# Splitting the interleaved first-layernorm row work on the vector engine into two halves per chunk step of the last head group

A Trainium2 kernel in raw Bass, reviewed for correctness before it was run.

## The reference

~~~python
import numpy as np
import jax
import jax.numpy as jnp
def _softmax(x, axis=-1):
    return jax.nn.softmax(x, axis=axis)
def _gelu(x):
    return jax.nn.gelu(x, approximate=True)
def _silu(x):
    return jax.nn.silu(x)
def _sigmoid(x):
    return jax.nn.sigmoid(x)
def _layernorm(x, axis=-1, eps=1e-05):
    m = jnp.mean(x, axis=axis, keepdims=True)
    v = jnp.var(x, axis=axis, keepdims=True)
    return (x - m) / jnp.sqrt(v + eps)
def _scatter_add(tgt, idx, src, axis=0):
    return tgt.at[idx].add(src)
def _segment_sum(src, seg, n):
    return jax.ops.segment_sum(src, seg, n)
kernel_name = 'mk_seq_postln_d1_jaxref_r4_fd8ac3'
def setup_inputs(seed: int=0):
    np.random.seed(seed)
    _w = jnp.asarray
    def _L0_attn_setup():
        import jax, jax.numpy as jnp
        import numpy as np
        B, T, D = (1, 512, 512)
        H, DK, DV, M = (16, 64, 128, 64)
        KEY_DIM, VALUE_DIM = (H * DK, H * DV)
        EPS = 1e-05
        CLAMP_MIN, CLAMP_MAX = (-32.0, 32.0)
        XAVIER_GAIN = 2.0 ** (-2.5)
        def _chunk_abc(q, k, v, s):
            scale = q.shape[-1] ** (-0.5)
            z = jax.lax.cumlogsumexp(s, axis=2)
            g = jnp.exp(jnp.concatenate([z[:, :, :1], z[:, :, :-1]], axis=2) - z)
            p = jnp.exp(s - z)
            tfirst = lambda x: jnp.moveaxis(x, 2, 0)
            qT, kT, vT, pT, gT = map(tfirst, (q * scale, k, v, p, g))
            b, h = (q.shape[0], q.shape[1])
            hk0 = jnp.zeros((b, h, q.shape[-1], s.shape[-1]), q.dtype)
            def step_k(hk, x):
                q_t, k_t, p_t, g_t = x
                hk = hk * g_t[:, :, None, :] + k_t[..., None] * p_t[:, :, None, :]
                return (hk, jnp.einsum('bhk,bhkm->bhm', q_t, hk))
            _, okT = jax.lax.scan(step_k, hk0, (qT, kT, pT, gT))
            pvT = jax.nn.softmax(okT, axis=-1)
            hv0 = jnp.zeros((b, h, s.shape[-1], v.shape[-1]), q.dtype)
            def step_v(hv, x):
                pv_t, v_t, p_t, g_t = x
                hv = hv * g_t[..., None] + p_t[..., None] * v_t[:, :, None, :]
                return (hv, jnp.einsum('bhm,bhmv->bhv', pv_t, hv))
            _, ovT = jax.lax.scan(step_v, hv0, (pvT, vT, pT, gT))
            return jnp.moveaxis(ovT, 0, 2)
        key = jax.random.key(seed)
        ks = jax.random.split(key, 8)
        def w(k, fan_in, fan_out):
            std = XAVIER_GAIN * np.sqrt(2.0 / (fan_in + fan_out))
            return jax.random.normal(k, (fan_in, fan_out), jnp.float32) * std
        return {'hidden_states': jax.random.normal(ks[0], (B, T, D), jnp.float32), 'Wq': w(ks[1], D, KEY_DIM), 'Wk': w(ks[2], D, KEY_DIM), 'Wv': w(ks[3], D, VALUE_DIM), 'Wg': w(ks[4], D, VALUE_DIM), 'Ws': w(ks[5], D, H * M), 'Wo': w(ks[6], VALUE_DIM, D), 'g_norm_weight': jnp.ones((DV,), jnp.float32)}
    _L0_attn_in = _L0_attn_setup()
    def _L0_ffn_setup():
        import jax, jax.numpy as jnp
        import numpy as np
        B, S, D, H = (4, 512, 512, 2048)
        def fwht(x):
            orig_shape = x.shape
            n = orig_shape[-1]
            x = x.reshape(-1, n)
            h = 1
            while h < n:
                xb = x.reshape(-1, n // (2 * h), 2, h)
                a = xb[:, :, 0, :]
                b = xb[:, :, 1, :]
                x = jnp.stack([a + b, a - b], axis=2).reshape(-1, n)
                h *= 2
            scale = jnp.asarray(1.0 / np.sqrt(n), dtype=x.dtype)
            return (x * scale).reshape(orig_shape)
        key = jax.random.key(seed)
        kx, k1, k2, k3 = jax.random.split(key, 4)
        x = jax.random.normal(kx, (B, S, D), dtype=jnp.float32)
        W1 = jax.random.normal(k1, (H, D), dtype=jnp.float32) * (1.0 / np.sqrt(D))
        W2 = jax.random.normal(k2, (D, H), dtype=jnp.float32) * (1.0 / np.sqrt(H))
        W3 = jax.random.normal(k3, (H, D), dtype=jnp.float32) * (1.0 / np.sqrt(D))
        return {'x': x, 'W1': W1, 'W2': W2, 'W3': W3}
    _L0_ffn_in = _L0_ffn_setup()
    _d = {'L0_attn_hidden_states': _L0_attn_in['hidden_states'], 'L0_attn_Wq': _L0_attn_in['Wq'], 'L0_attn_Wk': _L0_attn_in['Wk'], 'L0_attn_Wv': _L0_attn_in['Wv'], 'L0_attn_Wg': _L0_attn_in['Wg'], 'L0_attn_Ws': _L0_attn_in['Ws'], 'L0_attn_Wo': _L0_attn_in['Wo'], 'L0_attn_g_norm_weight': _L0_attn_in['g_norm_weight'], 'L0_ffn_W1': _L0_ffn_in['W1'], 'L0_ffn_W2': _L0_ffn_in['W2'], 'L0_ffn_W3': _L0_ffn_in['W3']}
    _x0 = _d['L0_attn_hidden_states']
    _d['L0_attn_hidden_states'] = jax.random.normal(jax.random.fold_in(jax.random.key(seed), 1), (2, 2048, 512), dtype=_x0.dtype)
    del _x0
    return _d
def reference(L0_attn_hidden_states, L0_attn_Wq, L0_attn_Wk, L0_attn_Wv, L0_attn_Wg, L0_attn_Ws, L0_attn_Wo, L0_attn_g_norm_weight, L0_ffn_W1, L0_ffn_W2, L0_ffn_W3):
    def _L0_attn_ref(hidden_states, Wq, Wk, Wv, Wg, Ws, Wo, g_norm_weight):
        import jax, jax.numpy as jnp
        import numpy as np
        B, T, D = (1, 512, 512)
        H, DK, DV, M = (16, 64, 128, 64)
        KEY_DIM, VALUE_DIM = (H * DK, H * DV)
        EPS = 1e-05
        CLAMP_MIN, CLAMP_MAX = (-32.0, 32.0)
        XAVIER_GAIN = 2.0 ** (-2.5)
        def _chunk_abc(q, k, v, s):
            scale = q.shape[-1] ** (-0.5)
            z = jax.lax.cumlogsumexp(s, axis=2)
            g = jnp.exp(jnp.concatenate([z[:, :, :1], z[:, :, :-1]], axis=2) - z)
            p = jnp.exp(s - z)
            tfirst = lambda x: jnp.moveaxis(x, 2, 0)
            qT, kT, vT, pT, gT = map(tfirst, (q * scale, k, v, p, g))
            b, h = (q.shape[0], q.shape[1])
            hk0 = jnp.zeros((b, h, q.shape[-1], s.shape[-1]), q.dtype)
            def step_k(hk, x):
                q_t, k_t, p_t, g_t = x
                hk = hk * g_t[:, :, None, :] + k_t[..., None] * p_t[:, :, None, :]
                return (hk, jnp.einsum('bhk,bhkm->bhm', q_t, hk))
            _, okT = jax.lax.scan(step_k, hk0, (qT, kT, pT, gT))
            pvT = jax.nn.softmax(okT, axis=-1)
            hv0 = jnp.zeros((b, h, s.shape[-1], v.shape[-1]), q.dtype)
            def step_v(hv, x):
                pv_t, v_t, p_t, g_t = x
                hv = hv * g_t[..., None] + p_t[..., None] * v_t[:, :, None, :]
                return (hv, jnp.einsum('bhm,bhmv->bhv', pv_t, hv))
            _, ovT = jax.lax.scan(step_v, hv0, (pvT, vT, pT, gT))
            return jnp.moveaxis(ovT, 0, 2)
        b, t, _ = hidden_states.shape
        to_heads = lambda x, d: jnp.transpose(x.reshape(b, t, H, d), (0, 2, 1, 3))
        q = to_heads(hidden_states @ Wq, DK)
        k = to_heads(hidden_states @ Wk, DK)
        v = to_heads(hidden_states @ Wv, DV)
        s = jnp.clip(to_heads(hidden_states @ Ws, M), CLAMP_MIN, CLAMP_MAX)
        o = jnp.transpose(_chunk_abc(q, k, v, s), (0, 2, 1, 3))
        g = (hidden_states @ Wg).reshape(b, t, H, DV)
        o = o * jax.lax.rsqrt(jnp.mean(jnp.square(o), axis=-1, keepdims=True) + EPS) * g_norm_weight
        o = o * (g * jax.nn.sigmoid(g))
        return o.reshape(b, t, VALUE_DIM) @ Wo
    def _L0_ffn_ref(x, W1, W2, W3):
        import jax, jax.numpy as jnp
        import numpy as np
        B, S, D, H = (4, 512, 512, 2048)
        def fwht(x):
            orig_shape = x.shape
            n = orig_shape[-1]
            x = x.reshape(-1, n)
            h = 1
            while h < n:
                xb = x.reshape(-1, n // (2 * h), 2, h)
                a = xb[:, :, 0, :]
                b = xb[:, :, 1, :]
                x = jnp.stack([a + b, a - b], axis=2).reshape(-1, n)
                h *= 2
            scale = jnp.asarray(1.0 / np.sqrt(n), dtype=x.dtype)
            return (x * scale).reshape(orig_shape)
        up_gate = jnp.einsum('bsd,hd->bsh', x, W1)
        up_lin = jnp.einsum('bsd,hd->bsh', x, W3)
        hidden = jax.nn.silu(up_gate) * up_lin
        hidden = fwht(hidden)
        out = jnp.einsum('bsh,dh->bsd', hidden, W2)
        return out
    x = L0_attn_hidden_states
    x = _layernorm(x + _L0_attn_ref(x, L0_attn_Wq, L0_attn_Wk, L0_attn_Wv, L0_attn_Wg, L0_attn_Ws, L0_attn_Wo, L0_attn_g_norm_weight), axis=-1)
    x = _layernorm(x + _L0_ffn_ref(x, L0_ffn_W1, L0_ffn_W2, L0_ffn_W3), axis=-1)
    return x
_drawn_inputs = setup_inputs
def setup_inputs(seed=0):
    import zlib
    import numpy as np
    out = dict(_drawn_inputs(seed))
    spreads = {'L0_attn_g_norm_weight': (1.0, 0.6)}
    factors = {'L0_attn_Wq': 8.0,
     'L0_attn_Wk': 8.0,
     'L0_attn_Wv': 5.125,
     'L0_attn_Wg': 5.15,
     'L0_attn_Ws': 8.0,
     'L0_attn_Wo': 5.149}
    for name, (base, spread) in spreads.items():
        noise = np.random.default_rng([zlib.crc32(name.encode()), seed]).standard_normal(out[name].shape)
        drawn = base * np.exp(spread * noise) if base else spread * noise
        out[name] = jnp.asarray(drawn.astype(out[name].dtype))
    for name, factor in factors.items():
        out[name] = (out[name] * factor).astype(out[name].dtype)
    return out
~~~

## The kernel before

This version passed the check below.

Parts that the change does not touch are left out, as marked.

~~~python
from contextlib import ExitStack
import numpy as np
import concourse.bass as bass
from concourse import mybir
ALU = mybir.AluOpType
ACT = mybir.ActivationFunctionType
AX_X = mybir.AxisListType.X
F32 = mybir.dt.float32
F32R = mybir.dt.float32r
P = 128
B, T, D = 2, 2048, 512
H, DK, DV, M = 16, 64, 128, 64
FF = 2048
EPS = 1e-5
CLAMP = 32.0
KT = D // P
HG = 4
NG = H // HG
PAIRS = HG // 2
ST = 2 * P
NB = T // ST
NCH = B * T // P
NST = B * T // ST
QC, KC, SC = 0, HG * DK, 2 * HG * DK
QKS = SC + HG * M
QKS_W = range(0, KT * QKS // 512)
V_W = range(QKS_W.stop, QKS_W.stop + KT)
G_W = range(V_W.stop, V_W.stop + KT)
O_W = range(G_W.stop, G_W.stop + HG)
PROJ_TILES, W_TILES = G_W.stop, O_W.stop
W_RING = 3
HT = 4
NHG = FF // (HT * P)
TT = 4
NFS = B * T // (TT * P)
NTILE = B * T // P
RING = 4
ONE = 1
def split_product(pe, out, terms):
    last = None
    for n, ((a_hi, a_lo), (b_hi, b_lo)) in enumerate(terms):
        pe.matmul(out, a_hi, b_hi, start=(n == 0), stop=False)
        pe.matmul(out, a_hi, b_lo, start=False, stop=False)
        last = pe.matmul(out, a_lo, b_hi, start=False, stop=(n == len(terms) - 1))
    return last
NEWTON = 1 + 3 * 3
def rsqrt(dve, x, y, a, step, base):
# ... lines 48 to 56 left out
def hadamard_of_w2(nc, consts, w2t, w2f):
    A = FF // P
    scale = float(np.float32(1.0 / np.sqrt(FF))) * 0.5
    NS = 4
    STEPS = (1, 2, 4, 8)
    with ExitStack() as ctx:
        sb = lambda n, s, d=F32: ctx.enter_context(nc.sbuf_tensor(n, s, d))
        sem = lambda n: ctx.enter_context(nc.semaphore(n))
# ... lines 65 to 67 left out
        bank = [ctx.enter_context(nc.psum_tensor(f"hbank{j}", [P, 4, P], F32)) for j in range(4)]
# ... lines 69 to 89 left out
        def _(dve):
            n = 0
            for s in range(NS):
                dve.wait_ge(slice_in[s % 2], 16 * (s // 2 + 1))
                for j, h in enumerate(STEPS):
                    if j:
                        dve.wait_ge(fly_done, n)
# ... lines 97 to 123 left out
def attention(nc, consts, x_tok, xt, wt, wo, gw, yacc, ln):
    with ExitStack() as ctx:
        sb = lambda n, s, d=F32: ctx.enter_context(nc.sbuf_tensor(n, s, d))
        ps = lambda n, s: ctx.enter_context(nc.psum_tensor(n, s, F32))
        sem = lambda n: ctx.enter_context(nc.semaphore(n))
# ... lines 129 to 264 left out
        def _(act):
            act.wait_ge(cst_in, 32)
            def x_high(g, i, b):
                for half in range(2):
                    act.wait_ge(x_staged[half], super_(g, i, b) * 16)
                    act.activation(x_hi[b][:, half * 2:half * 2 + 2, :].rearrange("p k t -> p (k t)"),
                                   x_stage[half][:, :], ACT.Copy).then_inc(x_hi_ready, 1)
            def w_high(g, *tiles):
                for w in tiles:
                    act.wait_ge(w_staged[w % W_RING], (W_TILES // W_RING * g + (w // W_RING + 1)) * 16)
                    if w in O_W:
                        act.activation(parts(w)[0], w_stage[w % W_RING][:, :], ACT.Copy, scale=gwc[:, 0:1])\
                            .then_inc(w_hi_ready, 1)
                    else:
                        act.activation(parts(w)[0], w_stage[w % W_RING][:, :], ACT.Copy).then_inc(w_hi_ready, 1)
            def exp_s(g, i, b):
                act.wait_ge(clipped, super_(g, i, b))
                act.activation(eT[b][:, :, :], eT[b][:, :, :], ACT.Exp).then_inc(e_ready, 1)
            def q_copy(g, i, b):
                act.wait_ge(q_done, super_(g, i, b))
                act.activation(qT[b][:, :, :], bk_g[:, :].rearrange("p (a t) -> p a t", a=PAIRS), ACT.Copy)\
                    .then_inc(q_ready, 1)
            def k_copy(g, i, b):
                act.wait_ge(k_done, super_(g, i, b))
                act.activation(kT[b][:, :, :], bk_v[:, :].rearrange("p (a t) -> p a t", a=PAIRS), ACT.Copy)\
                    .then_inc(k_ready, 1)
            def square_o(g, i, r):
                act.wait_ge(ov_done, chunk(g, i, r))
                act.activation(ow[:, :, :], bk_ov[:, :, :], ACT.Square).then_inc(sq_ready, 1)
            def o_high(g, i, r):
                act.wait_ge(oT_done, chunk(g, i, r))
                act.activation(oT_hi[:, :], bk_t[:, :], ACT.Copy).then_inc(oT_hi_ready, 1)
            w_high(0, *QKS_W)
            x_high(0, 0, 0)
            w_high(0, *V_W)
            exp_s(0, 0, 0)
            w_high(0, *G_W[:2])
            q_copy(0, 0, 0)
            k_copy(0, 0, 0)
            def one_step(g, i):
                start, end, last = is_at(i, 0), is_at(i, NB - 1), is_at(g, NG - 1)
                for r in range(4):
                    b = r // 2
                    n = chunk(g, i, r)
                    nxt = (i, 1) if r < 2 else (i + 1, 0)
                    more = not (end and last and r >= 2)
                    reload = end and r >= 2 and not last
                    if not (start and is_at(g, 0) and r < 2):
                        o_high(g, i, r - 2)
                    if start and r == 2:
                        if not is_at(g, 0):
                            act.wait_ge(y_done, ONE + NCH * g)
                        w_high(g, *O_W[:2])
                    if not (start and is_at(g, 0) and r == 0):
                        square_o(g, i, r - 1)
                    if start and r == 2:
                        w_high(g, *O_W[2:])
                    if reload and r == 2:
                        w_high(g + 1, *QKS_W[:2])
                    if r % 2 == 0 and more:
                        act.wait_ge(g_done, ONE + n - 1)
                        x_high(g, *nxt)
                    if reload and r == 2:
                        w_high(g + 1, QKS_W[2])
                    if start and r == 0:
                        w_high(g, *G_W[2:])
                    act.wait_ge(ke_done, n)
                    act.activation(ke[:, :, :, :], bk_t[:, :].rearrange("p (a c t) -> p a c t", a=2, c=2),
                                   ACT.Copy).then_inc(ke_ready, 1)
                    if reload and r == 2:
                        w_high(g + 1, QKS_W[3])
                    act.wait_ge(rz_done, n)
                    act.activation(rz[:, :, :], bk_u[:, 0:HG * M].rearrange("p (h m) -> p h m", h=HG),
                                   ACT.Copy).then_inc(rz_ready, 1)
                    if reload and r == 2:
                        w_high(g + 1, QKS_W[4])
                    act.wait_ge(v_done, n)
                    act.activation(v_tok[:, :, :], bk_v[:, :].rearrange("p (h v) -> p h v", h=HG),
                                   ACT.Copy).then_inc(v_ready, 1)
                    if reload and r == 2:
                        w_high(g + 1, QKS_W[5])
                    act.wait_ge(sub_ready, n)
                    act.activation(sm[:, :, :], sm[:, :, :], ACT.Exp, scale=DK ** -0.5).then_inc(exp_ready, 1)
                    if reload and r == 3:
                        w_high(g + 1, *V_W[:2])
                    act.wait_ge(g_done, ONE + n)
                    act.wait_ge(ow_ready, ONE + HG * (n - 1))
                    act.activation(gate[:, :], bk_g[:, :], ACT.Tanh, scale=0.5).then_inc(tanh_ready, 1)
                    if reload and r == 3:
                        w_high(g + 1, *V_W[2:])
                    act.wait_ge(pvT_done, n)
                    act.activation(pvT[:, :, :], bk_ok[:, 256:512].rearrange("p (a t) -> p a t", a=PAIRS),
                                   ACT.Copy).then_inc(pvT_ready, 1)
                    if reload and r == 3:
                        w_high(g + 1, *G_W[:2])
                    if more:
                        if r % 2 == 0:
                            exp_s(g, *nxt)
                        else:
                            q_copy(g, *nxt)
                            k_copy(g, *nxt)
            every_step(act, one_step)
            o_high(NG - 1, NB - 1, 2)
            square_o(NG - 1, NB - 1, 3)
            o_high(NG - 1, NB - 1, 3)
        @block.vector
        def _(dve):
            dve.wait_ge(cst_in, 32)
            dve.wait_ge(x_in, 64)
            def clip_s(g, i, b):
                dve.wait_ge(s_done, super_(g, i, b))
                dve.tensor_scalar(eT[b][:, :, :], bk_g[:, :].rearrange("p (a t) -> p a t", a=PAIRS),
                                  CLAMP, -CLAMP, ALU.min, ALU.max).then_inc(clipped, 1)
            def scan_e(g, i, b):
                dve.wait_ge(e_ready, super_(g, i, b))
                for a in range(PAIRS):
                    dve.tensor_tensor_scan(zT[b][:, a, :], eT[b][:, a, :], eT[b][:, a, :], carry[b][:, a:a + 1],
                                           ALU.add, ALU.max).then_inc(scanned, 1)
                dve.wait_ge(scanned, 2 * super_(g, i, b))
                dve.tensor_copy(carry[b][:, :], zT[b][:, :, ST - 1]).then_inc(carried, 1)
            def invert_z(g, i, b):
                dve.wait_ge(carried, super_(g, i, b))
                dve.reciprocal(zT[b][:, :, :], zT[b][:, :, :]).then_inc(z_ready, 1)
            def update_hv(g, i, r):
                b = r % 4 // 2
                dve.wait_ge(hv_done, chunk(g, i, r))
                upd = bk_u[:, :].rearrange("p (a c) -> p a c", a=PAIRS)
                for e in range(2):
                    rows, cols = slice(64 * e, 64 * e + 64), slice(DV * e, DV * e + DV)
                    dve.tensor_tensor(hv[b][rows, :, cols], hv[b][rows, :, cols], upd[rows, :, cols], ALU.add)\
                        .then_inc(hv_ready, 1)
            def update_hk(g, i, r):
                b = r // 2
                dve.wait_ge(hk_done, chunk(g, i, r))
                upd = bk_u[:, 256:512].rearrange("p (a c) -> p a c", a=PAIRS)
                for e in range(2):
                    rows, cols = slice(64 * e, 64 * e + 64), slice(M * e, M * e + M)
                    dve.tensor_tensor(hk[b][rows, :, cols], hk[b][rows, :, cols], upd[rows, :, cols], ALU.add)\
                        .then_inc(hk_ready, 1)
            def factor_o(g, i, r):
                n = chunk(g, i, r)
                dve.wait_ge(sq_ready, n)
                dve.tensor_reduce(ssq[:, :], ow[:, :, :], AX_X, ALU.add).then_inc(ssq_ready, 1)
                dve.wait_ge(ssq_ready, n)
                dve.wait_ge(rcp_ready, n)
                dve.tensor_tensor(t1[:, :], ssq[:, :], row_rcp[:, :], ALU.mult).then_inc(t1_ready, 1)
                dve.wait_ge(t1_ready, n)
                dve.tensor_tensor(t2[:, :], t1[:, :], row_rcp[:, :], ALU.mult).then_inc(t2_ready, 1)
                dve.wait_ge(t2_ready, n)
                dve.tensor_scalar(t1[:, :], t2[:, :], 1.0, DV * EPS, ALU.mult, ALU.add).then_inc(t3_ready, 1)
                dve.wait_ge(t3_ready, n)
                rsqrt(dve, t1[:, :], t3[:, :], t2[:, :], newton, NEWTON * (n - 1))
                dve.wait_ge(newton, NEWTON * n)
                dve.scalar_tensor_tensor(out=fac[:, :], in0=t3[:, :], scalar=0.5 * DV ** 0.5, in1=row_rcp[:, :],
                                         op0=ALU.mult, op1=ALU.mult).then_inc(fac_ready, 1)
            def gate_o(g, i, r):
                n = chunk(g, i, r)
                dve.wait_ge(fac_ready, n)
                dve.wait_ge(gate_ready, ONE + n)
                for h in range(HG):
                    dve.scalar_tensor_tensor(out=ow[:, h, :], in0=bk_ov[:, h, :], scalar=fac[:, h:h + 1],
                                             in1=gate[:, h * DV:(h + 1) * DV], op0=ALU.mult, op1=ALU.mult)\
                        .then_inc(ow_ready, 1)
            def o_low(g, i, r):
                dve.wait_ge(oT_hi_ready, chunk(g, i, r))
                dve.tensor_tensor(oT_lo[:, :], bk_t[:, :], oT_hi[:, :], ALU.subtract).then_inc(oT_lo_ready, 1)
            def add_y(g, i, r):
                before = (NB if is_at(i, 0) else i) - 1 if r < 0 else i
                at = T // P * (r % 4 // 2) + 2 * before + r % 2
                dve.wait_ge(y_done, ONE + chunk(g, i, r))
                dve.tensor_tensor(yacc[:, at, :], yacc[:, at, :], bk_v[:, :], ALU.add).then_inc(y_added, 1)
            stats, mv, var, rstd, spare = ln
            after = spare[:, 0:1]
            def norm_rows(s, r):
                tiles = [T // P * b + 2 * s + half for b in range(B) for half in range(2)]
                if r == 1:
                    dve.wait_ge(y_added, ONE + chunk(NG - 1, s, 3))
                    if not isinstance(s, int):
                        dve.memset(after, 0.0)
                    for j, t in enumerate(tiles):
                        dve.bn_stats(stats[:, j, :], yacc[:, t, :]).then_inc(ln_stat, 1)
                if r == 2:
                    dve.wait_ge(ln_stat, 4 * s + 4)
                    if not isinstance(s, int):
                        dve.memset(after, 0.0)
                    for j in range(4):
                        dve.bn_aggr(mv[:, j, :], stats[:, j, :]).then_inc(ln_mv, 1)
                    dve.wait_ge(ln_mv, 4 * s + 4)
                    dve.tensor_scalar(var[:, :], mv[:, :, 1], 1.0, EPS, ALU.mult, ALU.add).then_inc(ln_var, 1)
                    dve.wait_ge(ln_var, s + 1)
                    rsqrt(dve, var[:, :], rstd[:, :], spare[:, :], ln_newton, NEWTON * s)
                if r == 3:
                    dve.wait_ge(ln_newton, NEWTON * s + NEWTON)
                    for j, t in enumerate(tiles):
                        dve.tensor_scalar(yacc[:, t, :], yacc[:, t, :], mv[:, j, 0:1], rstd[:, j:j + 1],
                                          ALU.subtract, ALU.mult)
            def w_low(g, *tiles):
                for w in tiles:
                    hi, lo = parts(w)
                    dve.wait_ge(w_hi_ready, w_tile(g, w))
                    if w in O_W:
                        dve.scalar_tensor_tensor(out=lo, in0=w_stage[w % W_RING][:, :], scalar=gwc[:, 0:1], in1=hi,
                                                 op0=ALU.mult, op1=ALU.subtract).then_inc(w_lo_ready, 1)
                    else:
                        dve.tensor_tensor(lo, w_stage[w % W_RING][:, :], hi, ALU.subtract).then_inc(w_lo_ready, 1)
            def zero_states(b):
                for t in (hk[b][:, :, :], hv[b][:, :, :], carry[b][:, :]):
                    dve.memset(t, 0.0).then_inc(zeroed, 1)
            w_low(0, *QKS_W)
            zero_states(0)
            zero_states(1)
            clip_s(0, 0, 0)
            w_low(0, *V_W)
            dve.wait_ge(zeroed, 6)
            scan_e(0, 0, 0)
            invert_z(0, 0, 0)
            w_low(0, *G_W[:2])
            def one_step(g, i):
                start, end, last = is_at(i, 0), is_at(i, NB - 1), is_at(g, NG - 1)
                for r in range(4):
                    b = r // 2
                    n = chunk(g, i, r)
                    nxt = (i, 1) if r < 2 else (i + 1, 0)
                    first = start and is_at(g, 0) and r == 0
                    behind = start and is_at(g, 0) and r < 2
                    more = not (end and last and r >= 2)
                    reload = end and r >= 2 and not last
                    if not behind:
                        o_low(g, i, r - 2)
                    if start and r == 2:
                        w_low(g, O_W[0])
                    if not first:
                        update_hv(g, i, r - 1)
                    if start and r == 2:
                        w_low(g, O_W[1])
                    if reload and r == 2:
                        w_low(g + 1, QKS_W[0])
                    dve.wait_ge(qk_done, n)
                    mask = causal.unsqueeze(1).broadcast_to([P, PAIRS, P])
                    for e in range(2):
                        dve.tensor_tensor(qk[:, e], bk_ab[e][:, 0], mask, ALU.mult).then_inc(qk_ready, 1)
                    if start and r == 2:
                        w_low(g, *O_W[2:])
                    if start and r == 0:
                        w_low(g, *G_W[2:])
                    if reload and r == 2:
                        w_low(g + 1, QKS_W[1])
                    if (reload and r == 2) or (start and r == 0 and not first):
                        dve.wait_ge(hv_ready, ONE + 2 * n - 2)
                        dve.wait_ge(hk_ready, ONE + 2 * n - 2)
                        zero_states(0 if reload else 1)
                    if not first:
                        factor_o(g, i, r - 1)
                    if reload and r == 2:
                        w_low(g + 1, QKS_W[2])
                    if r % 2 == 1 and more:
                        if (start and r == 1) or (end and r == 3):
                            dve.wait_ge(zeroed, 6 * g + (6 if r == 1 else 9))
                        scan_e(g, *nxt)
                    dve.wait_ge(ok_done, n)
                    dve.wait_ge(rz_ready, n)
                    dve.tensor_tensor(sm[:, :, :], bk_ok[:, 0:HG * M].rearrange("p (h m) -> p h m", h=HG),
                                      rz[:, :, :], ALU.mult).then_inc(okz_ready, 1)
                    dve.wait_ge(okz_ready, n)
                    dve.tensor_reduce(row_max[:, :], sm[:, :, :], AX_X, ALU.max).then_inc(max_ready, 1)
                    dve.wait_ge(max_ready, n)
                    dve.tensor_tensor(sm[:, :, :], sm[:, :, :], row_max[:, :].unsqueeze(2).broadcast_to([P, HG, M]),
                                      ALU.subtract).then_inc(sub_ready, 1)
                    if reload and r == 2:
                        w_low(g + 1, QKS_W[3])
                    if not first:
                        gate_o(g, i, r - 1)
                    update_hk(g, i, r)
                    if reload and r == 2:
                        w_low(g + 1, QKS_W[4])
                    if reload and r == 3:
                        w_low(g + 1, V_W[0])
                    dve.wait_ge(exp_ready, n)
                    dve.tensor_tensor(pv[:, :, :], sm[:, :, :], rz[:, :, :], ALU.mult).then_inc(pv_ready, 1)
                    dve.tensor_reduce(row_sum[:, :], sm[:, :, :], AX_X, ALU.add).then_inc(sum_ready, 1)
                    if reload and r == 2:
                        w_low(g + 1, QKS_W[5])
                    if reload and r == 3:
                        w_low(g + 1, V_W[1])
                    dve.wait_ge(sum_ready, n)
                    dve.reciprocal(row_rcp[:, :], row_sum[:, :]).then_inc(rcp_ready, 1)
                    dve.wait_ge(tanh_ready, n)
                    dve.scalar_tensor_tensor(out=gate[:, :], in0=gate[:, :], scalar=1.0, in1=bk_g[:, :],
                                             op0=ALU.add, op1=ALU.mult).then_inc(gate_ready, 1)
                    if not behind:
                        add_y(g, i, r - 2)
                    if reload and r == 3:
                        w_low(g + 1, *V_W[2:])
                    if r % 2 == 1 and more:
                        invert_z(g, *nxt)
                    dve.wait_ge(ep_done, n)
                    for e in range(2):
                        dve.tensor_tensor(ep[:, e], bk_ab[e][:, 1], mask, ALU.mult).then_inc(ep_ready, 1)
                    if reload and r == 3:
                        w_low(g + 1, *G_W[:2])
                    if r % 2 == 0 and more:
                        clip_s(g, *nxt)
                    if last and r:
                        norm_rows(i - 1, r)
            every_step(dve, one_step)
            o_low(NG - 1, NB - 1, 2)
            update_hv(NG - 1, NB - 1, 3)
            factor_o(NG - 1, NB - 1, 3)
            gate_o(NG - 1, NB - 1, 3)
            add_y(NG - 1, NB - 1, 2)
            o_low(NG - 1, NB - 1, 3)
            add_y(NG - 1, NB - 1, 3)
        @block.tensor
        def _(pe):
            for started in (w_lo_ready, x_lo_ready, g_done, y_done, gate_ready, y_added, oT_lo_ready, ep_ready, hv_ready, hk_ready,
                            pvT_ready, ow_ready):
                pe.sem_inc(started, ONE)
            pe.wait_ge(cst_in, 32)
            def transposed(out, b, col, a):
                c = slice(col + a * P, col + a * P + P)
                return split_product(pe, out[:, a * ST:(a + 1) * ST],
                                     [((qks_hi[:, k, c], qks_lo[:, k, c]), (x_hi[b][:, k, :], x_lo[b][:, k, :]))
                                      for k in range(KT)])
            def by_token(out, b, half, hi, lo):
                t = slice(half * P, half * P + P)
                return split_product(pe, out[:, :],
                                     [((x_hi[b][:, k, t], x_lo[b][:, k, t]), (hi[:, k, :], lo[:, k, :]))
                                      for k in range(KT)])
            def values(g, i, r):
                b = r % 4 // 2
                n = chunk(g, i, r)
                pe.wait_ge(ep_ready, ONE + 2 * n)
                pe.wait_ge(hv_ready, ONE + 2 * n - 2)
                pe.wait_ge(ow_ready, ONE + 4 * n - 4)
                pe.wait_ge(v_ready, n)
                for a in range(PAIRS):
                    pe.matmul(bk_ov[:, 2 * a:2 * a + 2, :], pvT[:, a, :], hv[b][:, a, :].rearrange("p (e v) -> p e v", e=2),
                              start=True, stop=False)
                    for e in range(2):
                        mm = pe.matmul(bk_ov[:, 2 * a + e, :], ep[:, e, a, :], v_tok[:, 2 * a + e, :],
                                       start=False, stop=(e == 1))
                mm.then_inc(ov_done, 1)
                pe.wait_ge(hk_ready, ONE + 2 * n)
                for a in range(PAIRS):
                    mm = pe.matmul(bk_u[:, 256 * a:256 * a + 256], e_tok[:, a, :],
                                   v_tok[:, 2 * a:2 * a + 2, :].rearrange("p h v -> p (h v)"), start=True, stop=True)
                mm.then_inc(hv_done, 1)
            def turn_o(g, i, r):
                n = chunk(g, i, r)
                pe.wait_ge(ow_ready, ONE + 4 * n)
                for h in range(HG):
                    mm = pe.transpose(bk_t[:, P * h:P * h + P], ow[:, h, :], ident)
                mm.then_inc(oT_done, 1)
            def project_y(g, i, r):
                pe.wait_ge(oT_lo_ready, ONE + chunk(g, i, r))
                split_product(pe, bk_v[:, :], [((oT_hi[:, P * h:P * h + P], oT_lo[:, P * h:P * h + P]),
                                                (wo_hi[:, h, :], wo_lo[:, h, :])) for h in range(HG)])\
                    .then_inc(y_done, 1)
            pe.wait_ge(w_lo_ready, ONE + w_tile(0, QKS_W[-1]))
            pe.wait_ge(x_lo_ready, ONE + x_tile(0, 0, 0, 1))
            for a in range(PAIRS):
                mm = transposed(bk_g, 0, SC, a)
            mm.then_inc(s_done, 1)
            for a in range(PAIRS):
                mm = transposed(bk_v, 0, KC, a)
            mm.then_inc(k_done, 1)
            pe.wait_ge(clipped, 1)
            for a in range(PAIRS):
                mm = transposed(bk_g, 0, QC, a)
            mm.then_inc(q_done, 1)
            def one_step(g, i):
                start, end, last = is_at(i, 0), is_at(i, NB - 1), is_at(g, NG - 1)
                for r in range(4):
                    b, half = r // 2, r % 2
                    n = chunk(g, i, r)
                    nxt = (i, 1) if r < 2 else (i + 1, 0)
                    nb = 1 - b
                    m = super_(g, *nxt)
                    first = start and is_at(g, 0) and r == 0
                    more = not (end and last and r >= 2)
                    t = slice(half * P, half * P + P)
                    behind = start and is_at(g, 0) and r < 2
                    if not behind:
                        pe.wait_ge(ke_ready, n - 1)
                        turn_o(g, i, r - 2)
                    if not first:
                        values(g, i, r - 1)
                    if half == 0:
                        pe.wait_ge(k_ready, super_(g, i, b))
                        pe.wait_ge(e_ready, super_(g, i, b))
                        pe.wait_ge(q_ready, super_(g, i, b))
                        pe.wait_ge(z_ready, super_(g, i, b))
                    if not behind:
                        pe.wait_ge(oT_lo_ready, ONE + n - 2)
                    elif r == 1:
                        pe.wait_ge(ke_ready, n - 1)
                    for a in range(PAIRS):
                        pe.transpose(bk_t[:, P * a:P * a + P], kT[b][:, a, t], ident)
                    for a in range(PAIRS):
                        mm = pe.transpose(bk_t[:, 256 + P * a:256 + P * a + P], eT[b][:, a, t], ident)
                    mm.then_inc(ke_done, 1)
                    pe.wait_ge(ep_ready, ONE + 2 * n - 2)
                    for a in range(PAIRS):
                        for e in range(2):
                            rows = slice(64 * e, 64 * e + 64)
                            mm = pe.matmul(bk_ab[e][:, 0, a, :], kT[b][rows, a, t], qT[b][rows, a, t],
                                           start=True, stop=True)
                    mm.then_inc(qk_done, 1)
                    pe.wait_ge(hv_ready, ONE + 2 * n - 2)
                    for a in range(PAIRS):
                        mm = pe.transpose(bk_u[:, P * a:P * a + P], zT[b][:, a, t], ident)
                    mm.then_inc(rz_done, 1)
                    if half == 0:
                        pe.wait_ge(k_ready, super_(g, i, b))
                    elif behind:
                        pe.wait_ge(v_ready, n - 1)
                    else:
                        pe.wait_ge(y_added, ONE + n - 3)
                    if start and r == 0:
                        pe.wait_ge(w_lo_ready, ONE + w_tile(g, V_W[-1]))
                    by_token(bk_v, b, half, wv_hi, wv_lo).then_inc(v_done, 1)
                    pe.wait_ge(qk_ready, 2 * n)
                    pe.wait_ge(ke_ready, n)
                    pe.wait_ge(hk_ready, ONE + 2 * n - 2)
                    pe.wait_ge(pvT_ready, ONE + n - 1)
                    if start and half == 0:
                        pe.wait_ge(zeroed, 6 * g + 3 * (b + 1))
                    for a in range(PAIRS):
                        pe.matmul(bk_ok[:, P * a:P * a + P], qT[b][:, a, t], hk[b][:, a, :], start=True, stop=False)
                        for e in range(2):
                            o = P * a + M * e
                            mm = pe.matmul(bk_ok[:, o:o + M], qk[:, e, a, :], e_tok[:, a, M * e:M * e + M],
                                           start=False, stop=(e == 1))
                    mm.then_inc(ok_done, 1)
                    pe.wait_ge(rz_ready, n)
                    for a in range(PAIRS):
                        mm = pe.matmul(bk_u[:, 256 + P * a:256 + P * a + P], k_tok[:, a, :], e_tok[:, a, :],
                                       start=True, stop=True)
                    mm.then_inc(hk_done, 1)
                    if half == 0:
                        pe.wait_ge(q_ready, super_(g, i, b))
                    elif more:
                        pe.wait_ge(clipped, m)
                    else:
                        pe.wait_ge(gate_ready, ONE + n - 1)
                    if start and r == 0:
                        pe.wait_ge(w_lo_ready, ONE + w_tile(g, G_W[-1]))
                    by_token(bk_g, b, half, wg_hi, wg_lo).then_inc(g_done, 1)
                    pe.wait_ge(v_ready, n)
                    if start and r == 2:
                        pe.wait_ge(w_lo_ready, ONE + w_tile(g, O_W[-1]))
                    if not behind:
                        project_y(g, i, r - 2)
                    pe.wait_ge(pv_ready, n)
                    for a in range(PAIRS):
                        mm = pe.transpose(bk_ok[:, 256 + P * a:256 + P * a + P],
                                          pv[:, 2 * a:2 * a + 2, :].rearrange("p h m -> p (h m)"), ident)
                    mm.then_inc(pvT_done, 1)
                    if more:
                        pe.wait_ge(gate_ready, ONE + n)
                        if half == 0:
                            pe.wait_ge(x_lo_ready, ONE + x_tile(g, *nxt, 1))
                            if end and r == 2:
                                pe.wait_ge(w_lo_ready, ONE + w_tile(g + 1, QKS_W[-1]))
# ... lines 729 to 756 left out
def feed_forward(nc, consts, w13, w2f, x1t, yacc, ln, out):
    with ExitStack() as ctx:
        sb = lambda n, s, d=F32: ctx.enter_context(nc.sbuf_tensor(n, s, d))
        ps = lambda n, s: ctx.enter_context(nc.psum_tensor(n, s, F32))
        sem = lambda n: ctx.enter_context(nc.semaphore(n))
        NW = 3 * HT
# ... lines 763 to 790 left out
        LATE = [T // P * (b + 1) - 2 + half for b in range(B) for half in range(2)]
        UNITS = NFS - 1 + 4
        LAST = NHG - 1
# ... lines 794 to 932 left out
        def _(dve):
            def w_low(g, w):
                unit = unit_w2(g) if w >= W13 else unit_w13(g, w // KT)
                dve.wait_ge(st_hi, RING * unit + (w % RING + 1 - RING))
                dve.tensor_tensor(w_lo[:, w, :], stage[w % RING][:, :], w_hi[:, w, :], ALU.subtract)\
                    .then_inc(w_lo_ready, 1)
            for j, t in enumerate(LATE):
                dve.bn_stats(stats[:, j, :], yacc[:, t, :]).then_inc(stat_ready, 1)
            for j in range(4):
# ... lines 942 to 947 left out
            dve.wait_ge(ln_step, 1 + NEWTON)
            for j, t in enumerate(LATE):
                dve.tensor_scalar(yacc[:, t, :], yacc[:, t, :], mv[:, j, 0:1], rstd[:, j:j + 1],
                                  ALU.subtract, ALU.mult).then_inc(normed, 1)
# ... lines 952 to 1039 left out
def program(nc, consts, x_tok, xt, wt, wo, gw, w13, w2t, w2f, x1t, out):
    with ExitStack() as ctx:
        yacc = ctx.enter_context(nc.sbuf_tensor("yacc", [P, NTILE, D], F32))
        ln = [ctx.enter_context(nc.sbuf_tensor(n, s, F32)) for n, s in (
# ... lines 1044 to 1049 left out
def kernel(**inputs):
# ... lines 1051 to 1055 left out
    w1, w2, w3 = (np.asarray(inputs["L0_ffn_W" + c]) for c in "123")
    def tiles(w, n):
        return np.ascontiguousarray(w.reshape(KT, P, n, 512).transpose(0, 2, 1, 3))
    xt = np.ascontiguousarray(x.reshape(B, NB, ST, 2, 2, P).transpose(0, 1, 3, 5, 4, 2)).reshape(B, NB, 2, P, 512)
# ... lines 1060 to 1079 left out
    aps = [nc.dram_tensor(n, a.shape, mybir.dt.from_np(a.dtype), kind="ExternalInput").ap() for n, a in arrays.items()]
    w2f = nc.dram_tensor("w2f", (FF // P, P, D), F32, kind="Internal").ap()
    x1t = nc.dram_tensor("x1t", (NFS, P, KT, TT * P), F32, kind="Internal").ap()
    out = nc.dram_tensor("out", (B, T, D), F32, kind="ExternalOutput").ap()
# ... lines 1084 to 1087 left out
~~~

## The change

In the last head group, the vector engine normalises the finished rows of the previous step between its attention work, one stage per chunk (statistics, aggregation with rsqrt, scaling). The change divides each stage into two parts, one per batch for the statistics and the scaling, with aggregation and the Newton rsqrt split between them. Part 0 is issued right after the gate product and part 1 stays at the end of the chunk. The aim is to spread the work into shorter stretches so that the tensor engine waits less for vector results.

~~~diff
--- before.py
+++ after.py
@@ -434,29 +434,30 @@
                 dve.wait_ge(y_done, ONE + chunk(g, i, r))
                 dve.tensor_tensor(yacc[:, at, :], yacc[:, at, :], bk_v[:, :], ALU.add).then_inc(y_added, 1)
             stats, mv, var, rstd, spare = ln
             after = spare[:, 0:1]
-            def norm_rows(s, r):
-                tiles = [T // P * b + 2 * s + half for b in range(B) for half in range(2)]
+            def norm_rows(s, r, part):
+                tiles = [T // P * part + 2 * s + half for half in range(2)]
                 if r == 1:
                     dve.wait_ge(y_added, ONE + chunk(NG - 1, s, 3))
                     if not isinstance(s, int):
                         dve.memset(after, 0.0)
-                    for j, t in enumerate(tiles):
+                    for j, t in enumerate(tiles, 2 * part):
                         dve.bn_stats(stats[:, j, :], yacc[:, t, :]).then_inc(ln_stat, 1)
-                if r == 2:
+                if r == 2 and part == 0:
                     dve.wait_ge(ln_stat, 4 * s + 4)
                     if not isinstance(s, int):
                         dve.memset(after, 0.0)
                     for j in range(4):
                         dve.bn_aggr(mv[:, j, :], stats[:, j, :]).then_inc(ln_mv, 1)
                     dve.wait_ge(ln_mv, 4 * s + 4)
                     dve.tensor_scalar(var[:, :], mv[:, :, 1], 1.0, EPS, ALU.mult, ALU.add).then_inc(ln_var, 1)
+                if r == 2 and part == 1:
                     dve.wait_ge(ln_var, s + 1)
                     rsqrt(dve, var[:, :], rstd[:, :], spare[:, :], ln_newton, NEWTON * s)
                 if r == 3:
                     dve.wait_ge(ln_newton, NEWTON * s + NEWTON)
-                    for j, t in enumerate(tiles):
+                    for j, t in enumerate(tiles, 2 * part):
                         dve.tensor_scalar(yacc[:, t, :], yacc[:, t, :], mv[:, j, 0:1], rstd[:, j:j + 1],
                                           ALU.subtract, ALU.mult)
             def w_low(g, *tiles):
                 for w in tiles:
@@ -550,8 +551,10 @@
                     dve.reciprocal(row_rcp[:, :], row_sum[:, :]).then_inc(rcp_ready, 1)
                     dve.wait_ge(tanh_ready, n)
                     dve.scalar_tensor_tensor(out=gate[:, :], in0=gate[:, :], scalar=1.0, in1=bk_g[:, :],
                                              op0=ALU.add, op1=ALU.mult).then_inc(gate_ready, 1)
+                    if last and r:
+                        norm_rows(i - 1, r, 0)
                     if not behind:
                         add_y(g, i, r - 2)
                     if reload and r == 3:
                         w_low(g + 1, *V_W[2:])
@@ -564,9 +567,9 @@
                         w_low(g + 1, *G_W[:2])
                     if r % 2 == 0 and more:
                         clip_s(g, *nxt)
                     if last and r:
-                        norm_rows(i - 1, r)
+                        norm_rows(i - 1, r, 1)
             every_step(dve, one_step)
             o_low(NG - 1, NB - 1, 2)
             update_hv(NG - 1, NB - 1, 3)
             factor_o(NG - 1, NB - 1, 3)
~~~

## The check

The check is the build for the chip, then a run in the instruction-level simulator with its race detector on. The run must end, and the outputs must be finite and agree with the reference within bounds. The ways it can end:

A. it passes
B. a data race: two accesses to the same memory (SBUF, PSUM or DRAM) that nothing orders, a PSUM bank conflict among them
C. a semaphore race: a wait that different increments can meet, or an increment or clear that is not ordered with a wait and can change what the wait sees
D. deadlock or hang: instructions wait on each other for ever, whether the build finds the cycle, the simulator stops, or the run times out
E. NaN or inf turns up in an output or on the way
F. wrong values: finite, but they differ from the reference by more than the check allows
G. a read of memory that was never written or still holds another tile's data, or an access out of bounds
H. the build refuses the kernel: no space, an operand or instruction that the hardware rules do not allow, or a check of the builder such as low-precision accumulation
I. the chip stops the program with an error

## The review, before the run

**What moved.** `norm_rows(i - 1, r, 0)` now sits between the `gate_ready` instruction and `add_y(g, i, r - 2)`. Previously all of `norm_rows` came at the end of the chunk, after `add_y`. Every wait inside it must therefore be checked against that earlier place.

**Least trusted place: the r == 1 wait.** Part 0 keeps `dve.wait_ge(y_added, ONE + chunk(NG - 1, s, 3))` with s = i - 1. The visible waits imply chunk = 4·(8g + i) + r + 1. `y_added` starts at `ONE` through `pe.sem_inc(started, ONE)`, and each `add_y` adds one. No other visible code increments it.

Take g = 3, i = 1, r = 1:
- The chunk number is n = 102.
- With s = 0, chunk(3, 0, 3) = 100, so the wait asks for `y_added` ≥ 101.
- `add_y` lags by two chunks. At n = 101 it handled chunk 99, leaving `y_added` at 100.
- The increment to 101 comes from `add_y(3, 1, -1)` in this same chunk, and that is the next call after part 0.

Wait and increment are both on the vector engine's one in-order stream. The Trainium skill's PSUM page describes the VectorE queue as strict FIFO, so the later `add_y` cannot pass the blocked wait. The engine waits for its own next instruction.

**Can anything else release it?** The tensor engine can still run `project_y` for chunk 100 and raise `y_done`, but only `add_y` turns that into `y_added`. The tensor engine then stops in `values(g, i, 1)` at `ep_ready, ONE + 2 * n`, which is 205, because the vector engine issues those two `ep` products after the blocked place. The scalar engine stops by `square_o` at `ov_done` 102. All three are stuck.

The other trips do not alter this. If the step with i = 0 reached the call, its threshold would likewise be the chunk that the following `add_y` completes. The previous version placed the same wait after that `add_y`, so it was already satisfied.

**Was the threshold needed?** Part 0 covers only batch 0 tiles, which chunks (s, 0) and (s, 1) complete. `ONE + chunk(NG - 1, s, 1)` is 99 here and is already met at 100. The data is ready early enough, but the wait still names batch 1's last chunk.

**Checked, with the r == 1 wait set aside:**
- `ln_stat`: two `bn_stats` per part give 4 per step. Part 0 at r == 2 follows part 1 at r == 1, so `4 * s + 4` is reachable.
- `ln_mv`, `ln_var`: four aggregations and one variance come before part 1's wait `s + 1`, in order.
- `ln_newton`: rsqrt is issued in part 1 at r == 2, and both parts at r == 3 wait for `NEWTON * s + NEWTON`.
- Indices: `enumerate(tiles, 2 * part)` gives j = 0, 1 and then 2, 3, matching the old order over b and half.
- `yacc`: `add_y` at r == 2 and r == 3 touches step i's tiles, while the scaling touches step i - 1's.
- `after` aliases `spare[:, 0:1]`. The memsets fall in r == 1 and in part 0 of r == 2, and rsqrt uses `spare` later, in part 1. The earlier step's Newton chain was waited for at its r == 3.
- PSUM: `norm_rows` touches no bank. The delayed `add_y` still guards `bk_v` through `y_added, ONE + n - 3`.
- Shapes and numerics are unchanged, and no new tensor is allocated, so the build has nothing new to refuse.

Chances: A 2%, B 1%, C 1%, D 94%, E 0%, F 1%, G 0%, H 1%, I 0%.

Forecast: D

## The result

The version deadlocked.

~~~text
DeadlockException: Deadlock detected!
simulate(): machine quiescent with 45 timeline(s) still parked — deadlock:
  core 0 I-1230: parked on SemWait { wait: SyncWait { sync_type: semaphore, id: 121, ant_name: Some("k_done"), wait_mode: sem_ge_reg, wait_value: None, wait_reg: Some("Activation_tmp_1175") }, receive_overhead_ns: 8 }
  core 0 I-1232: parked on DeviceAcquire { device: Engine { engine: Activation, component: WAIT_STAGE }, role: OTHER, parts: DeviceParts { mask: 65535, mode: 0 } }
  core 0 I-1234: parked on DeviceAcquire { device: Engine { engine: Activation, component: WAIT_STAGE }, role: OTHER, parts: DeviceParts { mask: 65535, mode: 0 } }
  core 0 I-3232: parked on SemWait { wait: SyncWait { sync_type: semaphore, id: 168, ant_name: Some("y_added"), wait_mode: sem_ge_reg, wait_value: None, wait_reg: Some("DVE_tmp_3229") }, receive_overhead_ns: 7 }
  core 0 I-522: parked on SemWait { wait: SyncWait { sync_type: semaphore, id: 117, ant_name: Some("x_hi_ready"), wait_mode: sem_ge_reg, wait_value: None, wait_reg: Some("Pool_tmp_519") }, receive_overhead_ns: 35 }
  core 0 I-524: parked on DeviceAcquire { device: Engine { engine: Pool, component: WAIT_STAGE }, role: OTHER, parts: DeviceParts { mask: 65535, mode: 0 } }
  core 0 I-6678: parked on DeviceAcquire { device: Engine { engine: PE, component: WAIT_STAGE }, role: OTHER, parts: DeviceParts { mask: 65535, mode: 0 } }
  core 0 I-6678: parked on SemWait { wait: SyncWait { sync_type: semaphore, id: 168, ant_name: Some("y_added"), wait_mode: sem_ge_reg, wait_value: None, wait_reg: Some("PE_tmp_6436") }, receive_overhead_ns: 29 }
  core 0 I-6679: parked on DeviceAcquire { device: Engine { engine: PE, component: WAIT_STAGE }, role: OTHER, parts: DeviceParts { mask: 65535, mode: 0 } }
  core 0 I-6680: parked on DeviceAcquire { device: Engine { engine: PE, component: WAIT_STAGE }, role: OTHER, parts: DeviceParts { mask: 65535, mode: 0 } }
  core 0 I-6681: parked on DeviceAcquire { device: Engine { engine: PE, component: WAIT_STAGE }, role: OTHER, parts: DeviceParts { mask: 65535, mode: 0 } }
  core 0 I-6682: parked on DeviceAcquire { device: Engine { engine: PE, component: WAIT_STAGE }, role: OTHER, parts: DeviceParts { mask: 65535, mode: 0 } }
  core 0 I-6683: parked on DeviceAcquire { device: Engine { engine: PE, component: WAIT_STAGE }, role: OTHER, parts: DeviceParts { mask: 65535, mode: 0 } }
  core 0 I-6684: parked on DeviceAcquire { device: Engine { engine: PE, component: WAIT_STAGE }, role: OTHER, parts: DeviceParts { mask: 65535, mode: 0 } }
[cut]
~~~

## The repair

A later version passed the same check. Against the failing version:

~~~diff
--- before.py
+++ after.py
@@ -432,19 +432,19 @@
                 before = (NB if is_at(i, 0) else i) - 1 if r < 0 else i
                 at = T // P * (r % 4 // 2) + 2 * before + r % 2
                 dve.wait_ge(y_done, ONE + chunk(g, i, r))
                 dve.tensor_tensor(yacc[:, at, :], yacc[:, at, :], bk_v[:, :], ALU.add).then_inc(y_added, 1)
             stats, mv, var, rstd, spare = ln
             after = spare[:, 0:1]
             def norm_rows(s, r, part):
                 tiles = [T // P * part + 2 * s + half for half in range(2)]
                 if r == 1:
-                    dve.wait_ge(y_added, ONE + chunk(NG - 1, s, 3))
+                    dve.wait_ge(y_added, ONE + chunk(NG - 1, s, 1 + 2 * part))
                     if not isinstance(s, int):
                         dve.memset(after, 0.0)
                     for j, t in enumerate(tiles, 2 * part):
                         dve.bn_stats(stats[:, j, :], yacc[:, t, :]).then_inc(ln_stat, 1)
                 if r == 2 and part == 0:
                     dve.wait_ge(ln_stat, 4 * s + 4)
                     if not isinstance(s, int):
                         dve.memset(after, 0.0)
                     for j in range(4):
~~~

## Why

**The lines.** The call `norm_rows(i - 1, r, 0)` was placed directly above `add_y(g, i, r - 2)`. At r == 1 its first act is still `dve.wait_ge(y_added, ONE + chunk(NG - 1, s, 3))`.

**The arithmetic.** Let n be `chunk(g, i, 1)`, one per chunk as the code's `n - 2` offsets imply.
- With s = i - 1, `chunk(NG - 1, s, 3)` lies two chunks back, so the wait asks for ONE + n - 2.
- `add_y` runs two chunks late. The chunk before this one ended with `y_added` at ONE + (n - 1) - 2 = ONE + n - 3.
- The missing increment belongs to `add_y(g, i, -1)` in this same chunk, printed after the wait on the same engine. The vector engine waits for its own next call.

For g = 3, i = 1 this is 101 wanted against 100 held. The message prints no register value, so it does not name the trip.

**The message.** In the printed vector code only `norm_rows` waits on `y_added`. Part 1 waits after `add_y`, so DVE I-3232 fits part 0. The other engines fit the same chunk:
- The scalar engine is parked on `k_done`, which in its printed code only `k_copy` awaits, and inside `one_step` that call ends an odd chunk. It cannot be r == 3, because the scalar engine would first have to pass the wait of r == 2 on `sub_ready`, which the blocked vector engine cannot give.
- Before `k_copy` the scalar engine passed `pvT_done, n`. The tensor engine raises that after `project_y(g, i, r - 2)`, so the product `add_y` needs had already been issued.
- The tensor engine is parked on `y_added`. Its only printed wait on it asks ONE + n - 3 at r == 1, which is met, so the parked one lies in the lines left out. It comes before the `k_done` increment of `one_step`, which is left out too. A guard on `bk_v`, written by `project_y` and read by `k_copy`, would fit; this is an inference.
- Pool is parked on `x_hi_ready`. The scalar engine's next `x_high` stands at r == 2, after this `k_copy`.

So Pool waits for the scalar engine, that for the tensor engine, that for `add_y`, and `add_y` stands behind the vector engine's own wait.

**The repair.** One line changed: the threshold became `chunk(NG - 1, s, 1 + 2 * part)`.
- Part 0 now asks ONE + n - 4, which is met with one to spare.
- Part 1 still asks ONE + n - 2, after `add_y` has been issued.

This is a cure. Part 0 reads tiles `2 * s + half` of batch 0. By `at = T // P * (r % 4 // 2) + 2 * before + r % 2` those are written by `add_y` for chunks (s, 0) and (s, 1), and the new wait names the later one. The later version passed with the split, the early call and the `2 * part` indices unchanged, so none of those is a fault by itself.

Moving the part 0 call below `add_y` should also break the cycle (not run).

**Not settled.** `every_step` is left out, so the exact trip is open, and so is whether i = 0 of the last group reaches the call. The arithmetic is the same for either.

## On a chip

The chip would hang as well: the wait and the instruction that should satisfy it are in one in-order vector stream, so no instruction shown can raise `y_added` to the value it asks. This rests on the code's order and on the Trainium skill's page on debugging hangs, which lists unsatisfiable semaphore waits as a cause; no chip run is shown.

## The review in hindsight

The review was right in letter and cause. The deciding step was to compare, in one chunk, the value wanted with the value held: "the wait asks for `y_added` ≥ 101" against "leaving `y_added` at 100", and then to find the only increment in "the next call after part 0". Its remark that `ONE + chunk(NG - 1, s, 1)` "is already met at 100" is the threshold the repair uses.

One detail was wrong. It said "The tensor engine then stops in `values(g, i, 1)` at `ep_ready, ONE + 2 * n`", but the message shows the tensor engine parked earlier, on `y_added`, and the scalar engine on `k_done`. That tensor wait is in lines left out, so the place could not be read off; the stop should have been given as the latest possible one, as "stops by" did for the scalar engine. The verdict did not depend on it.

## What to carry to other kernels

When a call that begins with a semaphore wait is moved earlier in an engine's stream, find the instruction that makes the last increment it needs. If that instruction is on the same engine, it must still stand before the wait. When work is split into parts, recompute each part's threshold from the data that part reads and overwrites; a threshold kept from the whole can name an increment that now comes later.
